# A change to a kernel

A Trainium2 kernel in raw Bass. Each change is traced through the code before it is run; then its result is given, and at the end why.

## The inputs

The reference program's inputs, by name, type and shape:

~~~text
dense_ctx: float32 [2048, 16]
ids: int32 [2048, 39]
tbl_0: float32 [1000, 16]
tbl_1: float32 [125000, 16]
tbl_2: float32 [1250, 16]
tbl_3: float32 [12500, 16]
tbl_4: float32 [125000, 16]
tbl_5: float32 [1000, 16]
tbl_6: float32 [1000, 16]
tbl_7: float32 [125000, 16]
tbl_8: float32 [1250, 16]
tbl_9: float32 [1250, 16]
tbl_10: float32 [125000, 16]
tbl_11: float32 [125000, 16]
tbl_12: float32 [1000, 16]
tbl_13: float32 [12500, 16]
tbl_14: float32 [1250, 16]
tbl_15: float32 [12500, 16]
tbl_16: float32 [1000, 16]
tbl_17: float32 [1000, 16]
tbl_18: float32 [125000, 16]
tbl_19: float32 [1000, 16]
tbl_20: float32 [125000, 16]
tbl_21: float32 [1250, 16]
tbl_22: float32 [12500, 16]
tbl_23: float32 [1250, 16]
tbl_24: float32 [125000, 16]
tbl_25: float32 [1000, 16]
tbl_26: float32 [12500, 16]
tbl_27: float32 [12500, 16]
tbl_28: float32 [1000, 16]
tbl_29: float32 [12500, 16]
tbl_30: float32 [12500, 16]
tbl_31: float32 [1000, 16]
tbl_32: float32 [125000, 16]
tbl_33: float32 [125000, 16]
tbl_34: float32 [1000, 16]
tbl_35: float32 [12500, 16]
tbl_36: float32 [12500, 16]
tbl_37: float32 [12500, 16]
tbl_38: float32 [1000, 16]
W_top1: float32 [272, 512]
b_top1: float32 [512]
W_top2: float32 [512, 256]
b_top2: float32 [256]
W_top3: float32 [256, 1]
L0_rec_w0: float32 [39, 39, 128]
L0_rec_w1: float32 [39, 64, 128]
L0_rec_w2: float32 [39, 64, 128]
L0_rec_b0: float32 [128]
L0_rec_b1: float32 [128]
L0_rec_b2: float32 [128]
~~~

## The kernel

This version passes the check below.

~~~python
import numpy as np
import concourse.bass as bass
from concourse import mybir
from concourse.alu_op_type import AluOpType as ALU
from contextlib import ExitStack
BATCH, FIELDS, DIM = 2048, 39, 16
MAPS = 128
HALF = MAPS // 2
ROWS = 128
GROUPS = BATCH // ROWS
CHAN = DIM // 2
COLS = ROWS * CHAN
BANK = 512
CHUNKS = 2 * GROUPS
SHIFTS = FIELDS // 2 + 1
PER0 = 3
N0 = -(-SHIFTS // PER0)
N1 = -(-FIELDS // 2)
TILES = N1 + N0 + N1
LO = 64
SPLIT = LO + FIELDS
TRIPLE = FIELDS * PER0
PERIODIC = N1 * MAPS
BACK = PERIODIC + TRIPLE + PER0 * (N0 - 1)
PICK_W = BACK + TRIPLE
D1, D2, D3, DENSE = 272, 512, 256, 16
PAIRED = range(0, N1)
SQUARED = range(N1, N1 + N0)
LAST = range(N1 + N0, TILES)
PLAN = "FVFFVFFVFFVFFVFFVFFVFGFGFGFGGVGFGFGGGGGFGVGFGGF"
LAG = 3
SUB = 2
NP, NS = 5, 3
OFFSET = 9
def layer_of(j):
    return 1 if j in PAIRED else 0 if j in SQUARED else 2
def rows_of(j):
    if j in SQUARED:
        u = j - N1
        return FIELDS * min(PER0, SHIFTS - PER0 * u)
    t = j if j in PAIRED else j - N1 - N0
    return HALF * min(2, FIELDS - 2 * t)
def rank(j, kinds):
    return sum(PLAN[i] in kinds for i in range(j))
def earlier(j, kinds, ring):
    mine = rank(j, kinds) % ring
    for i in reversed(range(j)):
        if PLAN[i] in kinds and rank(i, kinds) % ring == mine:
            return 0, i
    for i in reversed(range(TILES)):
        if PLAN[i] in kinds and rank(i, kinds) % ring == mine:
            return 1, i
class Turn:
    def __init__(self, loop, plus):
        self.loop, self.plus = loop, plus
        self.fixed, self.odd = loop is None, plus % 2
    def shift(self, n):
        return Turn(self.loop, self.plus + n)
    def number(self):
        return self.plus
    def real(self):
        return not self.fixed or 0 <= self.plus < CHUNKS
    def count(self, per, plus):
        return self.linear(2 * per, per * self.plus + plus)
    def group(self, per, plus):
        return self.linear(per, per * (self.plus // 2) + plus)
    def linear(self, per, plus):
        return plus if self.fixed else self.loop * per + plus
def turns(engine, emit, loops=GROUPS - 1):
    for j in range(TILES):
        emit(Turn(None, -1), j)
    for p in range(2 * TILES + OFFSET):
        emit(Turn(None, p // TILES), p % TILES)
    with engine.Fori(1, loops) as g:
        for p in range(OFFSET, OFFSET + 2 * TILES):
            emit(Turn(g, p // TILES), p % TILES)
    for p in range(2 * loops * TILES + OFFSET, CHUNKS * TILES + OFFSET):
        emit(Turn(None, p // TILES), p % TILES)
def build(nc, a, out):
    f32, f32r, i32 = mybir.dt.float32, mybir.dt.float32r, mybir.dt.int32
    ACT, AX = mybir.ActivationFunctionType, mybir.AxisListType
    ALL, SPLITS = "FVG", "VG"
    plan_f, plan_r = PLAN.count("F"), TILES - PLAN.count("F")
    first_r = sum(PLAN[j] in SPLITS for j in SQUARED)
    kept = nc.dram_tensor("features", (GROUPS, 128, 2 * ROWS), f32, kind="Internal").ap()
    ctx = ExitStack()
    with ctx:
        def sb(name, shape, dt=f32):
            return ctx.enter_context(nc.sbuf_tensor(name, shape, dt))
        def ps(name, banks):
            return ctx.enter_context(nc.psum_tensor(name, [128, banks * BANK], f32))
        def sem(name):
            return ctx.enter_context(nc.semaphore(name))
        spread = sb("spread", [128, N1, COLS])
        w_plain = sb("w_plain", [128, max(plan_f, 1), MAPS])
        w_high = sb("w_high", [128, max(plan_r, 1), MAPS], f32r)
        w_low = sb("w_low", [128, max(plan_r, 1), MAPS], f32r)
        pick = sb("pick", [SPLIT, PICK_W], f32r)
        ident = sb("ident", [128, 128])
        bias = sb("bias", [128, 3])
        mark = sb("mark", [128, 2])
        rows_id = sb("rows_id", [ROWS, FIELDS], i32)
        landed = sb("landed", [ROWS, FIELDS, DIM])
        rows_x = sb("rows_x", [ROWS, FIELDS, DIM])
        x_split = sb("x_split", [SPLIT, COLS], f32r)
        x_thrice = sb("x_thrice", [TRIPLE, COLS])
        maps1 = sb("maps1", [128, COLS])
        direct01 = sb("direct01", [128, COLS])
        direct2 = sb("direct2", [128, COLS])
        sums = sb("sums", [128, 2, 2, ROWS])
        feat = sb("feat", [128, 2, ROWS])
        prod = sb("prod", [128, NP, COLS])
        if plan_r:
            high = sb("high", [128, NS, COLS], f32r)
            low = sb("low", [128, NS, COLS], f32r)
        zacc = [ps("zacc_a", 2), ps("zacc_b", 2)]
        maps2 = ps("maps2", 2)
        side = [ps("side_a", 1), ps("side_b", 1)]
        s_const = sem("s_const")
        s_wload = sem("s_wload")
        s_zero = sem("s_zero")
        s_prep = sem("s_prep")
        s_fold = sem("s_fold")
        s_ids = sem("s_ids")
        s_mark = sem("s_mark")
        s_gather = sem("s_gather")
        s_rows = sem("s_rows")
        s_side = sem("s_side")
        s_high = sem("s_high")
        s_low = sem("s_low")
        s_thrice = sem("s_thrice")
        s_spread = sem("s_spread")
        s_prod = sem("s_prod")
        s_square = sem("s_square")
        s_round = sem("s_round")
        s_lowv = sem("s_lowv")
        s_lowg = sem("s_lowg")
        s_mm = sem("s_mm")
        s_z0 = sem("s_z0")
        s_z1 = sem("s_z1")
        s_z2 = sem("s_z2")
        s_sum01 = sem("s_sum01")
        s_sum2 = sem("s_sum2")
        s_feat = sem("s_feat")
        s_kept = sem("s_kept")
        s_feats = [sem(f"s_feats{n}") for n in range(4)]
        s_mlp = sem("s_mlp")
        s_dense = sem("s_dense")
        s_dense_c = sem("s_dense_c")
        s_h = sem("s_h")
        s_hc = sem("s_hc")
        s_out = sem("s_out")
        def n_kind(turn, j, kinds):
            at_start = sum(PLAN[i] in kinds for i in SQUARED)
            if turn.fixed and turn.number() < 0:
                return rank(j, kinds) - rank(N1, kinds)
            if turn.fixed and turn.number() == CHUNKS - 1 and j in LAST:
                return turn.count(rank(TILES, kinds), rank(j, kinds))
            return turn.count(rank(TILES, kinds), at_start + rank(j, kinds))
        def n_tile(turn, j):
            return n_kind(turn, j, ALL)
        def n_prod(turn, j):
            return turn.count(2 * N1, j if j in PAIRED else j - N0)
        def n_square(turn, j):
            return turn.shift(1).count(2 * N0, 2 * (j - N1))
        def n_side(turn, use):
            return turn.count(SIDES, use)
        TURN_X, THRICE, SQUARE_X, SPREAD_X = 0, 2, 4, 4 + 2 * N0
        SIDES = SPREAD_X + 2 * N1
        def has(turn, j):
            if j in SQUARED:
                return turn.shift(1).real()
            return turn.real()
        def before(turn, j, kinds, ring):
            back, i = earlier(j, kinds, ring)
            then = turn.shift(-back) if back else turn
            if then.fixed and not has(then, i):
                return before(then, i, kinds, ring) if then.number() >= 0 or i in LAST else None
            return then, i
        def slot(j, kinds, ring):
            return rank(j, kinds) % ring
        staged = spread[:, :, :].rearrange("p t c -> p (t c)")
        st0a = staged[:, 0:N0 * MAPS].rearrange("p (t s) -> p t s", s=MAPS)
        st0b = staged[:, N0 * MAPS:2 * N0 * MAPS].rearrange("p (t s) -> p t s", s=MAPS)
        st1 = staged[:, 2 * N0 * MAPS:(2 * N0 + N1) * MAPS].rearrange("p (t s) -> p t s", s=MAPS)
        st2 = staged[:, (2 * N0 + N1) * MAPS:(2 * N0 + 2 * N1) * MAPS].rearrange("p (t s) -> p t s", s=MAPS)
        st_pick = staged[0:SPLIT, 8192:8192 + PICK_W]
        at = [0]
        def mlp(parts, n):
            at[0] += n
            return staged[0:parts, at[0] - n:at[0]]
        m_w1 = mlp(128, 2 * D2).rearrange("p (t n) -> p t n", t=2)
        m_w1d = mlp(DENSE, D2)
        m_w2 = mlp(128, 4 * D3).rearrange("p (t n) -> p t n", t=4)
        m_w3 = mlp(128, 2)
        m_b1 = mlp(128, 4)
        m_b2 = mlp(128, 2)
        m_dense = mlp(128, GROUPS * DENSE).rearrange("p (g e) -> p g e", e=DENSE)
        m_ctx = mlp(DENSE, BATCH)
        m_h1 = mlp(128, 2 * 4 * BANK).rearrange("p (b t n) -> p b t n", b=2, t=4)
        m_h2 = mlp(128, 2 * 2 * BANK).rearrange("p (b t n) -> p b t n", b=2, t=2)
        m_y = mlp(1, BATCH)
        m_feats = mlp(128, GROUPS * 2 * ROWS).rearrange("p (g w b) -> p g w b", g=GROUPS, w=2)
        def mlp_bank(n, m):
            k = 7 * n + m
            return zacc[k % 4 // 2][:, k % 2 * BANK:(k % 2 + 1) * BANK]
        w0, w1, w2 = a["L0_rec_w0"], a["L0_rec_w1"], a["L0_rec_w2"]
        FULL = N1 - 1
        block = ctx.enter_context(nc.Block())
        @block.sync
        def _(sp):
            ids = a["ids"]
            sp.dma_start(rows_id[:, :], ids[0:ROWS, :]).then_inc(s_ids, 16)
            sp.dma_start(st_pick, a["pick"]).then_inc(s_const, 16)
            sp.dma_start(ident[:, :], a["ident"]).then_inc(s_const, 16)
            for n, b in enumerate(("L0_rec_b0", "L0_rec_b1", "L0_rec_b2")):
                sp.dma_start(bias[:, n:n + 1], a[b].rearrange("(p o) -> p o", o=1)).then_inc(s_const, 16)
            for w, st in ((w1, st1), (w2, st2)):
                flat = w.rearrange("h k s -> (h k) s")
                sp.dma_start(st[:, 0:FULL, :], flat[0:FULL * 128, :].rearrange("(t p) s -> p t s", p=128)
                             ).then_inc(s_wload, 16)
                sp.dma_start(st[0:HALF, FULL, :], flat[FULL * 128:, :]).then_inc(s_wload, 16)
            flat = w0.rearrange("h k s -> (h k) s")
            sp.wait_ge(s_zero, 1)
            for u, s, lo, hi in W0_RUNS:
                f, g = (lo - s) % FIELDS, (lo + PER0 * u) % FIELDS
                for st, start in ((st0a, f * FIELDS + g), (st0b, g * FIELDS + f)):
                    if st is st0b and u == s == 0:
                        continue
                    stop = start + (hi - lo - 1) * (FIELDS + 1) + 1
                    sp.dma_start(st[s * FIELDS + lo:s * FIELDS + hi, u, :], flat[start:stop:FIELDS + 1, :]
                                 ).then_inc(s_wload, 16)
            with sp.Fori(1, GROUPS) as g:
                sp.wait_ge(s_gather, g * (16 * FIELDS))
                sp.dma_start(rows_id[:, :], ids[bass.ds(g * ROWS, ROWS), :]).then_inc(s_ids, 16)
            sp.wait_ge(s_prod, 2 * N1 * CHUNKS)
            wt1, wt2 = a["W_top1"], a["W_top2"]
            loads = [
                (m_w1[0:HALF, 0, :], wt1[HALF:2 * HALF, :]), (m_w1[HALF:128, 0, :], wt1[0:HALF, :]),
                (m_w1[:, 1, :], wt1[MAPS:2 * MAPS, :]), (m_w1d, wt1[2 * MAPS:D1, :]),
                (m_w2, wt2.rearrange("(t p) n -> p t n", p=128)),
                (m_w3, a["W_top3"].rearrange("(t p) o -> p (t o)", p=128)),
                (m_b1, a["b_top1"].rearrange("(t p) -> p t", p=128)),
                (m_b2, a["b_top2"].rearrange("(t p) -> p t", p=128)),
                (m_dense, a["dense_ctx"].rearrange("(g p) e -> p g e", p=128)),
            ]
            assert len(loads) == MLP_LOADS
            PER = BANK // ROWS
            for dst, src in loads:
                sp.dma_start(dst, src, allow_slow_non_contiguous=True).then_inc(s_mlp, 16)
            for n in range(4):
                sp.wait_ge(s_kept, 16 * PER * (n + 1))
                sp.dma_start(m_feats[:, PER * n:PER * (n + 1), :, :].rearrange("p g w b -> p g (w b)"),
                             kept[PER * n:PER * (n + 1), :, :].rearrange("g p c -> p g c")).then_inc(s_feats[n], 16)
            sp.wait_ge(s_hc, 28)
            sp.dma_start(out.rearrange("b o -> o b"), m_y[0:1, :]).then_inc(s_out, 16)
            sp.wait_ge(s_out, 16)
        @block.gpsimd
        def _(pool):
            tables = [a[f"tbl_{f}"] for f in range(FIELDS)]
            nc.gpsimd.memset(mark[:, :], 0.0).then_inc(s_mark, 1)
            def gather(f):
                nc.gpsimd.indirect_dma_start(
                    out=landed[:, f, :], out_offset=None, in_=tables[f],
                    in_offset=bass.IndirectOffsetOnAxis(ap=rows_id[:, f:f + 1], axis=0),
                ).then_inc(s_gather, 16)
            def emit(turn, j):
                if turn.fixed and turn.number() == -1 and j == 0:
                    pool.wait_ge(s_ids, 16)
                    for f in range(FIELDS):
                        gather(f)
                nxt = turn.shift(3 if turn.odd else 2)
                half = FIELDS // 2 + 1
                f = j if turn.odd else half + j
                if nxt.real() and f < (half if turn.odd else FIELDS):
                    if turn.odd and j == 0:
                        pool.wait_ge(s_ids, nxt.group(16, 16))
                        pool.wait_ge(s_rows, nxt.group(1, 0))
                        pool.wait_ge(s_mark, nxt.group(1, 0))
                        nc.gpsimd.tensor_tensor(mark[:, 0:1], mark[:, 0:1], mark[:, 1:2], ALU.add
                                                ).then_inc(s_mark, 1)
                    gather(f)
                if PLAN[j] == "G" and has(turn, j):
                    s = slot(j, SPLITS, NS)
                    p = slot(j, ALL, NP)
                    rows = rows_of(j)
                    pool.wait_ge(s_round, n_kind(turn, j, SPLITS) + 1)
                    was = before(turn, j, SPLITS, NS)
                    if was:
                        pool.wait_ge(s_mm, n_tile(*was) + 1)
                    nc.gpsimd.tensor_tensor(low[0:rows, s, :], prod[0:rows, p, :], high[0:rows, s, :],
                                            ALU.subtract).then_inc(s_lowg, 1)
            turns(pool, emit, GROUPS - 2)
        @block.scalar
        def _(act):
            def take(turn, layer):
                z = zacc[(turn.odd + {1: 0, 0: 1, 2: 0}[layer]) % 2]
                b = bias[:, layer:layer + 1]
                if layer == 2:
                    act.wait_ge(s_mm, n_tile(turn, TILES - 1) + 1)
                    if not turn.fixed or turn.number() > 0:
                        act.wait_ge(s_sum2, turn.count(1, 0))
                    nc.scalar.activation(direct2[:, :], z[:, :], ACT.Relu, bias=b).then_inc(s_z2, 1)
                    return
                if layer == 0:
                    act.wait_ge(s_mm, n_tile(turn, N1 + N0 - 1) + 1)
                    if turn.real():
                        act.wait_ge(s_prod, turn.count(2 * N1, N1))
                        act.wait_ge(s_sum01, turn.count(1, 1))
                    to, keep, s = maps1, HALF, s_z0
                else:
                    act.wait_ge(s_mm, n_tile(turn, N1 - 1) + 1)
                    if not turn.fixed or turn.number() > 0:
                        act.wait_ge(s_prod, turn.count(2 * N1, 0))
                        act.wait_ge(s_sum01, turn.count(1, 0))
                    to, keep, s = maps2, 0, s_z1
                nc.scalar.activation(to[0:HALF, :], z[0:HALF, :], ACT.Relu, bias=b[0:HALF, :])
                nc.scalar.activation(to[HALF:128, :], z[0:HALF, :], ACT.Relu, bias=b[0:HALF, :])
                nc.scalar.activation(direct01[keep:keep + HALF, :], z[HALF:128, :], ACT.Relu,
                                     bias=b[HALF:128, :]).then_inc(s, 1)
            def spread_tile(turn, t):
                nxt = turn.shift(1)
                rows = rows_of(t)
                for hf in range(2):
                    use = SPREAD_X + 2 * t + hf
                    act.wait_ge(s_side, n_side(nxt, use) + 1)
                    if turn.real() and hf == 0:
                        act.wait_ge(s_prod, n_prod(turn, N1 + N0 + t) + 1)
                    nc.scalar.activation(spread[0:rows, t, hf * BANK:(hf + 1) * BANK],
                                         side[use % 2][0:rows, :], ACT.Copy).then_inc(s_spread, 1)
            def emit(turn, j):
                nxt, last = turn.shift(1), turn.shift(-1)
                if turn.fixed and turn.number() == -1 and j == 0:
                    act.wait_ge(s_gather, 16 * FIELDS)
                    nc.scalar.activation(rows_x[:, :, :], landed[:, :, :], ACT.Copy).then_inc(s_rows, 1)
                    act.wait_ge(s_const, 16 * 5)
                    act.wait_ge(s_prep, 1)
                    act.wait_ge(s_zero, 2)
                if PLAN[j] in SPLITS and has(turn, j):
                    s, p, rows = slot(j, SPLITS, NS), slot(j, ALL, NP), rows_of(j)
                    if j in SQUARED:
                        act.wait_ge(s_square, n_square(turn, j) + 2)
                    else:
                        act.wait_ge(s_prod, n_prod(turn, j) + 1)
                    was = before(turn, j, SPLITS, NS)
                    if was:
                        act.wait_ge(s_mm, n_tile(*was) + 1)
                    nc.scalar.activation(high[0:rows, s, :], prod[0:rows, p, :], ACT.Copy
                                         ).then_inc(s_round, 1)
                if nxt.real():
                    if j in (1 + LAG, 3 + LAG):
                        hf = (j - 1 - LAG) // 2
                        act.wait_ge(s_side, n_side(nxt, TURN_X + hf) + 1)
                        nc.scalar.activation(x_split[0:FIELDS, hf * BANK:(hf + 1) * BANK],
                                             side[hf][0:FIELDS, :], ACT.Copy).then_inc(s_high, 1)
                    if j in (8 + LAG, 9 + LAG):
                        hf = j - 8 - LAG
                        act.wait_ge(s_side, n_side(nxt, THRICE + hf) + 1)
                        if turn.real():
                            act.wait_ge(s_square, turn.count(2 * N0, 2 * N0))
                        nc.scalar.activation(x_thrice[:, hf * BANK:(hf + 1) * BANK],
                                             side[hf][0:TRIPLE, :], ACT.Copy).then_inc(s_thrice, 1)
                    if j == N1 + N0 - 1 + LAG:
                        take(turn, 0)
                    t = j - N1 - N0 - LAG
                    if 0 <= t:
                        spread_tile(turn, t)
                if j < LAG and turn.real():
                    spread_tile(last, N1 - LAG + j)
                if j == N1 - 1 + LAG and turn.real():
                    take(turn, 1)
                if j == LAG - 1 and last.real():
                    take(last, 2)
                if j == 12 and not turn.odd and turn.shift(-2).real():
                    before_ = turn.shift(-2)
                    act.wait_ge(s_feat, before_.group(2, 2))
                    act.dma_start(kept[bass.ds(before_.group(1, 0), 1), :, :].rearrange("g p c -> p (g c)"),
                                  feat[:, :, :].rearrange("p w b -> p (w b)")).then_inc(s_kept, 16)
                if j == 40 and not turn.odd and turn.shift(2).real():
                    act.wait_ge(s_gather, turn.group(16 * FIELDS, 2 * 16 * FIELDS))
                    act.wait_ge(s_side, n_side(nxt, TURN_X + 1) + 1)
                    nc.scalar.activation(rows_x[:, :, :], landed[:, :, :], ACT.Copy).then_inc(s_rows, 1)
            turns(act, emit)
            act.wait_ge(s_feat, 2 * GROUPS)
            act.dma_start(kept[GROUPS - 1, :, :], feat[:, :, :].rearrange("p w b -> p (w b)")).then_inc(s_kept, 16)
            act.wait_ge(s_mlp, 16 * MLP_LOADS)
            for n in range(4):
                act.wait_ge(s_dense, n + 1)
                nc.scalar.activation(m_ctx[:, n * BANK:(n + 1) * BANK], side[n % 2][0:DENSE, :], ACT.Copy
                                     ).then_inc(s_dense_c, 1)
            for n in range(4):
                for m in range(7):
                    act.wait_ge(s_h, 7 * n + m + 1)
                    bank = mlp_bank(n, m)
                    if m < 4:
                        nc.scalar.activation(m_h1[:, n % 2, m, :], bank, ACT.Relu, bias=m_b1[:, m:m + 1]
                                             ).then_inc(s_hc, 1)
                    elif m < 6:
                        nc.scalar.activation(m_h2[:, n % 2, m - 4, :], bank, ACT.Relu, bias=m_b2[:, m - 4:m - 3]
                                             ).then_inc(s_hc, 1)
                    else:
                        nc.scalar.activation(m_y[0:1, n * BANK:(n + 1) * BANK], bank[0:1, :], ACT.Copy
                                             ).then_inc(s_hc, 1)
        @block.vector
        def _(dve):
            nc.vector.memset(st0b[:, 0, :], 0.0).then_inc(s_zero, 1)
            nc.vector.memset(x_split[32:64, :].bitcast(f32), 0.0).then_inc(s_zero, 1)
            dve.wait_ge(s_const, 16 * 5)
            nc.vector.tensor_copy(pick[:, :], st_pick)
            dve.wait_ge(s_wload, 16 * N_WLOADS)
            nc.vector.tensor_tensor(st0a[0:TRIPLE, 0:N0 - 1, :], st0a[0:TRIPLE, 0:N0 - 1, :], st0b[0:TRIPLE, 0:N0 - 1, :],
                                    ALU.add)
            tail = rows_of(N1 + N0 - 1)
            nc.vector.tensor_tensor(st0a[0:tail, N0 - 1, :], st0a[0:tail, N0 - 1, :], st0b[0:tail, N0 - 1, :],
                                    ALU.add).then_inc(s_fold, 1)
            dve.wait_ge(s_fold, 1)
            for j in range(TILES):
                rows = rows_of(j)
                src = (st1[0:rows, j, :] if j in PAIRED else st0a[0:rows, j - N1, :] if j in SQUARED
                       else st2[0:rows, j - N1 - N0, :])
                if PLAN[j] == "F":
                    last = nc.vector.tensor_copy(w_plain[0:rows, rank(j, "F"), :], src)
                else:
                    last = nc.vector.tensor_copy(w_high[0:rows, rank(j, SPLITS), :], src)
            last.then_inc(s_fold, 1)
            dve.wait_ge(s_fold, 2)
            for j in range(TILES):
                rows = rows_of(j)
                src = (st1[0:rows, j, :] if j in PAIRED else st0a[0:rows, j - N1, :] if j in SQUARED
                       else st2[0:rows, j - N1 - N0, :])
                if PLAN[j] != "F":
                    r = rank(j, SPLITS)
                    last = nc.vector.tensor_tensor(w_low[0:rows, r, :], src, w_high[0:rows, r, :], ALU.subtract)
            if plan_r:
                last.then_inc(s_fold, 1)
                dve.wait_ge(s_fold, 3)
            nc.vector.memset(sums[:, :, :, :], 0.0).then_inc(s_prep, 1)
            def low_part(turn, j):
                s, p, rows = slot(j, SPLITS, NS), slot(j, ALL, NP), rows_of(j)
                dve.wait_ge(s_round, n_kind(turn, j, SPLITS) + 1)
                was = before(turn, j, SPLITS, NS)
                if was:
                    dve.wait_ge(s_mm, n_tile(*was) + 1)
                nc.vector.tensor_tensor(low[0:rows, s, :], prod[0:rows, p, :], high[0:rows, s, :],
                                        ALU.subtract).then_inc(s_lowv, 1)
            def product(turn, j):
                rows = rows_of(j)
                to = prod[0:rows, slot(j, ALL, NP), :]
                was = before(turn, j, ALL, NP)
                if was:
                    k = PLAN[was[1]]
                    if k == "F":
                        dve.wait_ge(s_mm, n_tile(*was) + 1)
                    else:
                        dve.wait_ge(s_lowv if k == "V" else s_lowg, n_kind(*was, k) + 1)
                if j in SQUARED:
                    u, nxt = j - N1, turn.shift(1)
                    if u == 0:
                        dve.wait_ge(s_thrice, nxt.count(2, 2))
                    for hf in range(2):
                        use = SQUARE_X + 2 * u + hf
                        dve.wait_ge(s_side, n_side(nxt, use) + 1)
                        nc.vector.tensor_tensor(to[:, hf * BANK:(hf + 1) * BANK], side[use % 2][0:rows, :],
                                                x_thrice[0:rows, hf * BANK:(hf + 1) * BANK], ALU.mult
                                                ).then_inc(s_square, 1)
                    return
                t = j if j in PAIRED else j - N1 - N0
                if j in PAIRED:
                    if t == 0:
                        dve.wait_ge(s_z0, turn.count(1, 1))
                    dve.wait_ge(s_spread, turn.count(2 * N1, 2 * t + 2))
                elif t == 0:
                    dve.wait_ge(s_z1, turn.count(1, 1))
                maps = maps1 if j in PAIRED else maps2
                nc.vector.tensor_tensor(to, spread[0:rows, t, :], maps[0:rows, :], ALU.mult).then_inc(s_prod, 1)
            def channel_sum(turn, which):
                src, ready, done = ((direct01, s_z1, s_sum01), (direct2, s_z2, s_sum2))[which]
                dve.wait_ge(ready, turn.count(1, 1))
                if not turn.odd and (not turn.fixed or turn.number() > 0):
                    dve.wait_ge(s_feat, turn.count(1, 0))
                nc.vector.tensor_reduce(sums[:, which, turn.odd, :],
                                        src[:, :].rearrange("p (d b) -> p b d", b=ROWS), AX.X, ALU.add
                                        ).then_inc(done, 1)
            def feature(turn, which):
                dve.wait_ge((s_sum01, s_sum2)[which], turn.count(1, 1))
                if which == 0 and (not turn.fixed or turn.number() > 1):
                    dve.wait_ge(s_kept, turn.group(16, 0))
                nc.vector.tensor_tensor(feat[:, which, :],
                                        sums[:, which, 0, :], sums[:, which, 1, :], ALU.add).then_inc(s_feat, 1)
            def emit(turn, j):
                nxt, last = turn.shift(1), turn.shift(-1)
                if has(turn, j):
                    product(turn, j)
                then, i = (turn, j - SUB) if j >= SUB else (last, j - SUB + TILES)
                if PLAN[i] == "V" and has(then, i):
                    low_part(then, i)
                if nxt.real() and j in (7, 8):
                    hf = j - 7
                    dve.wait_ge(s_high, nxt.count(2, hf + 1))
                    nc.vector.tensor_tensor(x_split[LO:SPLIT, hf * BANK:(hf + 1) * BANK], side[hf][0:FIELDS, :],
                                            x_split[0:FIELDS, hf * BANK:(hf + 1) * BANK], ALU.subtract
                                            ).then_inc(s_low, 1)
                if turn.real() and j == N1 + LAG + 2:
                    channel_sum(turn, 0)
                if turn.real() and turn.odd and j == N1 + LAG + 4:
                    feature(turn, 0)
                if last.real() and j == LAG + 2:
                    channel_sum(last, 1)
                if last.real() and last.odd and j == LAG + 4:
                    feature(last, 1)
            turns(dve, emit)
        @block.tensor
        def _(pe):
            def contract(turn, j):
                layer = layer_of(j)
                z = zacc[(turn.odd + {1: 0, 0: 1, 2: 0}[layer]) % 2]
                rows = rows_of(j)
                of = {1: PAIRED, 0: SQUARED, 2: LAST}[layer]
                first, last = j == of[0], j == of[-1]
                if first and layer == 1:
                    pe.wait_ge(s_z0, turn.count(1, 1))
                    if not turn.fixed or turn.number() > 0:
                        pe.wait_ge(s_z1, turn.count(1, 0))
                if first and layer == 0 and turn.real():
                    if not turn.fixed or turn.number() > 0:
                        pe.wait_ge(s_z2, turn.count(1, 0))
                if first and layer == 2:
                    pe.wait_ge(s_z1, turn.count(1, 1))
                def mm(hf, w, x, start, stop):
                    return nc.tensor.matmul(z[:, hf * BANK:(hf + 1) * BANK], w, x[:, hf * BANK:(hf + 1) * BANK],
                                            start=start, stop=stop)
                if PLAN[j] == "F":
                    if j in SQUARED:
                        pe.wait_ge(s_square, n_square(turn, j) + 2)
                    else:
                        pe.wait_ge(s_prod, n_prod(turn, j) + 1)
                    x = prod[0:rows, slot(j, ALL, NP), :]
                    for hf in range(2):
                        done = mm(hf, w_plain[0:rows, rank(j, "F"), :], x, first, last)
                else:
                    s, r = slot(j, SPLITS, NS), rank(j, SPLITS)
                    wh, wl = w_high[0:rows, r, :], w_low[0:rows, r, :]
                    pe.wait_ge(s_round, n_kind(turn, j, SPLITS) + 1)
                    for hf in range(2):
                        mm(hf, wl, high[0:rows, s, :], first, False)
                    for hf in range(2):
                        mm(hf, wh, high[0:rows, s, :], False, False)
                    k = PLAN[j]
                    pe.wait_ge(s_lowv if k == "V" else s_lowg, n_kind(turn, j, k) + 1)
                    for hf in range(2):
                        done = mm(hf, wh, low[0:rows, s, :], False, last)
                done.then_inc(s_mm, 1)
            def side_work(turn, j):
                nxt = turn.shift(1)
                if not nxt.real():
                    return
                xh = [x_split[:, hf * BANK:(hf + 1) * BANK] for hf in range(2)]
                if j in (1, 3):
                    hf = (j - 1) // 2
                    if hf == 0:
                        pe.wait_ge(s_rows, nxt.group(1, 1))
                    if turn.real():
                        pe.wait_ge(s_spread, turn.count(2 * N1, 2 * N1 - 1 + hf))
                    for d in range(CHAN // 2):
                        done = nc.tensor.matmul(side[hf][0:FIELDS, d * ROWS:(d + 1) * ROWS],
                                                rows_x[:, :, nxt.odd * CHAN + hf * CHAN // 2 + d], ident[:, :],
                                                start=d == 0, stop=d == CHAN // 2 - 1, skip_group_check=True)
                    done.then_inc(s_side, 1)
                if j in (8, 9):
                    hf = j - 8
                    pe.wait_ge(s_low, nxt.count(2, hf + 1))
                    nc.tensor.matmul(side[hf][0:TRIPLE, :],
                                     pick[:, BACK:BACK + TRIPLE], xh[hf],
                                     start=True, stop=True).then_inc(s_side, 1)
                u = j - N1 + 3
                if 0 <= u < N0:
                    sel = pick[:, PERIODIC + PER0 * u:PERIODIC + PER0 * u + TRIPLE]
                    for hf in range(2):
                        if u == 0:
                            pe.wait_ge(s_thrice, nxt.count(2, hf + 1))
                        else:
                            pe.wait_ge(s_square, nxt.count(2 * N0, 2 * u - 1 + hf))
                        nc.tensor.matmul(side[hf][0:TRIPLE, :], sel, xh[hf],
                                         start=True, stop=True).then_inc(s_side, 1)
                t = j - N1 - N0
                if 0 <= t:
                    for hf in range(2):
                        if t == 0:
                            pe.wait_ge(s_square, nxt.count(2 * N0, 2 * N0 - 1 + hf))
                        else:
                            pe.wait_ge(s_spread, nxt.count(2 * N1, 2 * t - 1 + hf))
                        nc.tensor.matmul(side[hf][:, :], pick[:, t * MAPS:(t + 1) * MAPS], xh[hf],
                                         start=True, stop=True).then_inc(s_side, 1)
            def emit(turn, j):
                if turn.fixed and turn.number() == -1 and j == 0:
                    pe.wait_ge(s_const, 16 * 5)
                    pe.wait_ge(s_prep, 1)
                if has(turn, j):
                    contract(turn, j)
                side_work(turn, j)
            turns(pe, emit)
            pe.wait_ge(s_mlp, 16 * MLP_LOADS)
            for n in range(4):
                if n >= 2:
                    pe.wait_ge(s_dense_c, n - 1)
                for g in range(4):
                    done = nc.tensor.matmul(side[n % 2][0:DENSE, g * ROWS:(g + 1) * ROWS], m_dense[:, 4 * n + g, :],
                                            ident[:, :], start=g == 0, stop=g == 3, skip_group_check=True)
                done.then_inc(s_dense, 1)
            pe.wait_ge(s_z2, CHUNKS)
            for n in range(4):
                cols = slice(n * BANK, (n + 1) * BANK)
                x = m_feats[:, n * BANK // ROWS:(n + 1) * BANK // ROWS, :, :]
                for m in range(7):
                    k = 7 * n + m
                    if m == 0:
                        pe.wait_ge(s_dense_c, n + 1)
                        pe.wait_ge(s_feats[n], 16)
                    if m in (4, 6):
                        pe.wait_ge(s_hc, k)
                    elif k >= 4:
                        pe.wait_ge(s_hc, k - 3)
                    bank = mlp_bank(n, m)
                    if m < 4:
                        ms = slice(m * 128, (m + 1) * 128)
                        nc.tensor.matmul(bank, m_w1[:, 0, ms], x[:, :, 0, :], start=True, stop=False)
                        nc.tensor.matmul(bank, m_w1[:, 1, ms], x[:, :, 1, :], start=False, stop=False)
                        done = nc.tensor.matmul(bank, m_w1d[:, ms], m_ctx[:, cols], start=False, stop=True)
                    elif m < 6:
                        ms = slice((m - 4) * 128, (m - 3) * 128)
                        for q in range(4):
                            done = nc.tensor.matmul(bank, m_w2[:, q, ms], m_h1[:, n % 2, q, :],
                                                    start=q == 0, stop=q == 3)
                    else:
                        for q in range(2):
                            done = nc.tensor.matmul(bank[0:1, :], m_w3[:, q:q + 1], m_h2[:, n % 2, q, :],
                                                    start=q == 0, stop=q == 1)
                    done.then_inc(s_h, 1)
MLP_LOADS = 9
def w0_runs():
    runs = []
    for j in range(SHIFTS):
        u, s = divmod(j, PER0)
        cuts = sorted({0, s, FIELDS - PER0 * u, FIELDS})
        runs += [(u, s, lo, hi) for lo, hi in zip(cuts, cuts[1:])]
    return runs
W0_RUNS = w0_runs()
N_WLOADS = 4 + 2 * len(W0_RUNS) - sum(u == s == 0 for u, s, _, _ in W0_RUNS)
def selections():
    pick = np.zeros((SPLIT, PICK_W), np.float32)
    for at in (0, LO):
        for f in range(FIELDS):
            pick[at + f, f * HALF:(f + 1) * HALF] = 1.0
            pick[at + f, PERIODIC + f:BACK:FIELDS] = 1.0
            for s in range(PER0):
                pick[at + f, BACK + s * FIELDS + (f + s) % FIELDS] = 1.0
    return pick
def kernel(**inputs):
    import concourse.bacc as _bacc
    from concourse.bass_utils import run_bass_kernel_spmd as _run
    nc = _bacc.Bacc("TRN2", target_bir_lowering=False, num_devices=1)
    arrays, args = {}, {}
    given = {name: np.ascontiguousarray(x) for name, x in inputs.items()}
    given["pick"] = selections()
    given["ident"] = np.eye(128, dtype=np.float32)
    for name, x in given.items():
        arrays[f"in_{name}"] = x
        args[name] = nc.dram_tensor(f"in_{name}", x.shape, mybir.dt.from_np(x.dtype), kind="ExternalInput").ap()
    out = nc.dram_tensor("out", (BATCH, 1), mybir.dt.float32, kind="ExternalOutput").ap()
    build(nc, args, out)
    return _run(nc, [arrays], core_ids=[0]).results[0]["out"]
~~~

## The check

Each version is built for the chip and then run in the instruction-level simulator with its race detector on. The run must end, and the outputs must be finite and agree with the reference within bounds. A version can fail by a data race, a semaphore race, a deadlock, NaN or inf, wrong values, a read of memory that it has not written, or a refusal by the build. The simulator fills memory that was never written with NaN and refuses most reads of bytes that still belong to an earlier tile. The race detector takes semaphore waits and drains, with what follows from them, as order. Queue order serves between TensorE's matmuls and transposes, except in the row-tile case below; on another engine it does not order a compute instruction's write after an earlier compute instruction's read, whatever the distance. It also counts as data races, when nothing orders them, two engines on one PSUM bank and 32-partition quadrant, reads included; two matmuls from different row tiles of one tiling mode into one bank and quadrant; and two Pool instructions in which different Q7 cores both read or both write the same 16 partitions, the cores being counted from each operand's start partition. A wait on an engine's compute instruction covers its earlier compute instructions. Most reads of SBUF or PSUM bytes last written under another tensor's name are refused, padding included.

## Change 1, to the kernel above

~~~diff
--- before.py
+++ after.py
@@ -30,7 +30,7 @@
 PLAN = "FVFFVFFVFFVFFVFFVFFVFGFGFGFGGVGFGFGGGGGFGVGFGGF"
 LAG = 3
 SUB = 2
-NP, NS = 5, 3
+NP, NH, NL, LATE, LZ = 5, 3, 3, 2, 4
 OFFSET = 9
 def layer_of(j):
     return 1 if j in PAIRED else 0 if j in SQUARED else 2
@@ -111,8 +111,8 @@
         feat = sb("feat", [128, 2, ROWS])
         prod = sb("prod", [128, NP, COLS])
         if plan_r:
-            high = sb("high", [128, NS, COLS], f32r)
-            low = sb("low", [128, NS, COLS], f32r)
+            high = sb("high", [128, NH, COLS], f32r)
+            low = sb("low", [128, NL, COLS], f32r)
         zacc = [ps("zacc_a", 2), ps("zacc_b", 2)]
         maps2 = ps("maps2", 2)
         side = [ps("side_a", 1), ps("side_b", 1)]
@@ -157,8 +157,32 @@
             if turn.fixed and turn.number() == CHUNKS - 1 and j in LAST:
                 return turn.count(rank(TILES, kinds), rank(j, kinds))
             return turn.count(rank(TILES, kinds), at_start + rank(j, kinds))
-        def n_tile(turn, j):
-            return n_kind(turn, j, ALL)
+        def n_tile(turn, j, plus=0):
+            if turn.fixed and turn.number() < 0:
+                return j - N1 + plus
+            missing = N0 if turn.fixed and turn.number() == CHUNKS - 1 and j in LAST else 0
+            return turn.count(TILES, N0 + LATE + j - missing + plus)
+        def n_late(turn, j):
+            return n_tile(turn, j, LATE)
+        def tail(of):
+            split = [j for j in of if PLAN[j] in SPLITS]
+            return split[-1] if split and split[-1] + LATE >= of[-1] else None
+        def n_whole(turn, of):
+            end = tail(of)
+            extra = 1 + (0 if end is None else end + LATE - of[-1])
+            return n_tile(turn, of[-1], extra)
+        def step_back(turn, j, n):
+            for _ in range(n):
+                j -= 1
+                if j < 0:
+                    turn, j = turn.shift(-1), TILES - 1
+                    if turn.fixed and turn.number() < 0:
+                        return None
+                while not has(turn, j):
+                    j -= 1
+                    if j < 0:
+                        return None
+            return turn, j
         def n_prod(turn, j):
             return turn.count(2 * N1, j if j in PAIRED else j - N0)
         def n_square(turn, j):
@@ -281,14 +305,13 @@
                                                 ).then_inc(s_mark, 1)
                     gather(f)
                 if PLAN[j] == "G" and has(turn, j):
-                    s = slot(j, SPLITS, NS)
-                    p = slot(j, ALL, NP)
-                    rows = rows_of(j)
+                    h, s = slot(j, SPLITS, NH), slot(j, SPLITS, NL)
+                    p, rows = slot(j, ALL, NP), rows_of(j)
                     pool.wait_ge(s_round, n_kind(turn, j, SPLITS) + 1)
-                    was = before(turn, j, SPLITS, NS)
+                    was = before(turn, j, SPLITS, NL)
                     if was:
-                        pool.wait_ge(s_mm, n_tile(*was) + 1)
-                    nc.gpsimd.tensor_tensor(low[0:rows, s, :], prod[0:rows, p, :], high[0:rows, s, :],
+                        pool.wait_ge(s_mm, n_late(*was) + 1)
+                    nc.gpsimd.tensor_tensor(low[0:rows, s, :], prod[0:rows, p, :], high[0:rows, h, :],
                                             ALU.subtract).then_inc(s_lowg, 1)
             turns(pool, emit, GROUPS - 2)
         @block.scalar
@@ -297,19 +320,19 @@
                 z = zacc[(turn.odd + {1: 0, 0: 1, 2: 0}[layer]) % 2]
                 b = bias[:, layer:layer + 1]
                 if layer == 2:
-                    act.wait_ge(s_mm, n_tile(turn, TILES - 1) + 1)
+                    act.wait_ge(s_mm, n_whole(turn, LAST))
                     if not turn.fixed or turn.number() > 0:
                         act.wait_ge(s_sum2, turn.count(1, 0))
                     nc.scalar.activation(direct2[:, :], z[:, :], ACT.Relu, bias=b).then_inc(s_z2, 1)
                     return
                 if layer == 0:
-                    act.wait_ge(s_mm, n_tile(turn, N1 + N0 - 1) + 1)
+                    act.wait_ge(s_mm, n_whole(turn, SQUARED))
                     if turn.real():
                         act.wait_ge(s_prod, turn.count(2 * N1, N1))
                         act.wait_ge(s_sum01, turn.count(1, 1))
                     to, keep, s = maps1, HALF, s_z0
                 else:
-                    act.wait_ge(s_mm, n_tile(turn, N1 - 1) + 1)
+                    act.wait_ge(s_mm, n_whole(turn, PAIRED))
                     if not turn.fixed or turn.number() > 0:
                         act.wait_ge(s_prod, turn.count(2 * N1, 0))
                         act.wait_ge(s_sum01, turn.count(1, 0))
@@ -337,15 +360,17 @@
                     act.wait_ge(s_prep, 1)
                     act.wait_ge(s_zero, 2)
                 if PLAN[j] in SPLITS and has(turn, j):
-                    s, p, rows = slot(j, SPLITS, NS), slot(j, ALL, NP), rows_of(j)
+                    h, p, rows = slot(j, SPLITS, NH), slot(j, ALL, NP), rows_of(j)
                     if j in SQUARED:
                         act.wait_ge(s_square, n_square(turn, j) + 2)
                     else:
                         act.wait_ge(s_prod, n_prod(turn, j) + 1)
-                    was = before(turn, j, SPLITS, NS)
+                    was = before(turn, j, SPLITS, NH)
                     if was:
+                        k = PLAN[was[1]]
+                        act.wait_ge(s_lowv if k == "V" else s_lowg, n_kind(*was, k) + 1)
                         act.wait_ge(s_mm, n_tile(*was) + 1)
-                    nc.scalar.activation(high[0:rows, s, :], prod[0:rows, p, :], ACT.Copy
+                    nc.scalar.activation(high[0:rows, h, :], prod[0:rows, p, :], ACT.Copy
                                          ).then_inc(s_round, 1)
                 if nxt.real():
                     if j in (1 + LAG, 3 + LAG):
@@ -360,16 +385,16 @@
                             act.wait_ge(s_square, turn.count(2 * N0, 2 * N0))
                         nc.scalar.activation(x_thrice[:, hf * BANK:(hf + 1) * BANK],
                                              side[hf][0:TRIPLE, :], ACT.Copy).then_inc(s_thrice, 1)
-                    if j == N1 + N0 - 1 + LAG:
+                    if j == N1 + N0 - 1 + LZ:
                         take(turn, 0)
                     t = j - N1 - N0 - LAG
                     if 0 <= t:
                         spread_tile(turn, t)
                 if j < LAG and turn.real():
                     spread_tile(last, N1 - LAG + j)
-                if j == N1 - 1 + LAG and turn.real():
+                if j == N1 - 1 + LZ and turn.real():
                     take(turn, 1)
-                if j == LAG - 1 and last.real():
+                if j == LZ - 1 and last.real():
                     take(last, 2)
                 if j == 12 and not turn.odd and turn.shift(-2).real():
                     before_ = turn.shift(-2)
@@ -436,12 +461,13 @@
                 dve.wait_ge(s_fold, 3)
             nc.vector.memset(sums[:, :, :, :], 0.0).then_inc(s_prep, 1)
             def low_part(turn, j):
-                s, p, rows = slot(j, SPLITS, NS), slot(j, ALL, NP), rows_of(j)
+                h, s = slot(j, SPLITS, NH), slot(j, SPLITS, NL)
+                p, rows = slot(j, ALL, NP), rows_of(j)
                 dve.wait_ge(s_round, n_kind(turn, j, SPLITS) + 1)
-                was = before(turn, j, SPLITS, NS)
+                was = before(turn, j, SPLITS, NL)
                 if was:
-                    dve.wait_ge(s_mm, n_tile(*was) + 1)
-                nc.vector.tensor_tensor(low[0:rows, s, :], prod[0:rows, p, :], high[0:rows, s, :],
+                    dve.wait_ge(s_mm, n_late(*was) + 1)
+                nc.vector.tensor_tensor(low[0:rows, s, :], prod[0:rows, p, :], high[0:rows, h, :],
                                         ALU.subtract).then_inc(s_lowv, 1)
             def product(turn, j):
                 rows = rows_of(j)
@@ -500,13 +526,13 @@
                     nc.vector.tensor_tensor(x_split[LO:SPLIT, hf * BANK:(hf + 1) * BANK], side[hf][0:FIELDS, :],
                                             x_split[0:FIELDS, hf * BANK:(hf + 1) * BANK], ALU.subtract
                                             ).then_inc(s_low, 1)
-                if turn.real() and j == N1 + LAG + 2:
+                if turn.real() and j == N1 + LZ + 2:
                     channel_sum(turn, 0)
-                if turn.real() and turn.odd and j == N1 + LAG + 4:
+                if turn.real() and turn.odd and j == N1 + LZ + 4:
                     feature(turn, 0)
-                if last.real() and j == LAG + 2:
+                if last.real() and j == LZ + 2:
                     channel_sum(last, 1)
-                if last.real() and last.odd and j == LAG + 4:
+                if last.real() and last.odd and j == LZ + 4:
                     feature(last, 1)
             turns(dve, emit)
         @block.tensor
@@ -516,7 +542,7 @@
                 z = zacc[(turn.odd + {1: 0, 0: 1, 2: 0}[layer]) % 2]
                 rows = rows_of(j)
                 of = {1: PAIRED, 0: SQUARED, 2: LAST}[layer]
-                first, last = j == of[0], j == of[-1]
+                first, last = j == of[0], j == of[-1] and tail(of) is None
                 if first and layer == 1:
                     pe.wait_ge(s_z0, turn.count(1, 1))
                     if not turn.fixed or turn.number() > 0:
@@ -538,18 +564,24 @@
                     for hf in range(2):
                         done = mm(hf, w_plain[0:rows, rank(j, "F"), :], x, first, last)
                 else:
-                    s, r = slot(j, SPLITS, NS), rank(j, SPLITS)
-                    wh, wl = w_high[0:rows, r, :], w_low[0:rows, r, :]
+                    h, r = slot(j, SPLITS, NH), rank(j, SPLITS)
                     pe.wait_ge(s_round, n_kind(turn, j, SPLITS) + 1)
                     for hf in range(2):
-                        mm(hf, wl, high[0:rows, s, :], first, False)
+                        mm(hf, w_low[0:rows, r, :], high[0:rows, h, :], first, False)
                     for hf in range(2):
-                        mm(hf, wh, high[0:rows, s, :], False, False)
-                    k = PLAN[j]
-                    pe.wait_ge(s_lowv if k == "V" else s_lowg, n_kind(turn, j, k) + 1)
-                    for hf in range(2):
-                        done = mm(hf, wh, low[0:rows, s, :], False, last)
-                done.then_inc(s_mm, 1)
+                        done = mm(hf, w_high[0:rows, r, :], high[0:rows, h, :], False, False)
+                return done
+            def contract_low(turn, j):
+                layer, rows, k = layer_of(j), rows_of(j), PLAN[j]
+                z = zacc[(turn.odd + {1: 0, 0: 1, 2: 0}[layer]) % 2]
+                s, r = slot(j, SPLITS, NL), rank(j, SPLITS)
+                last = j == tail({1: PAIRED, 0: SQUARED, 2: LAST}[layer])
+                pe.wait_ge(s_lowv if k == "V" else s_lowg, n_kind(turn, j, k) + 1)
+                for hf in range(2):
+                    cols = slice(hf * BANK, (hf + 1) * BANK)
+                    done = nc.tensor.matmul(z[:, cols], w_high[0:rows, r, :], low[0:rows, s, cols],
+                                            start=False, stop=last)
+                return done
             def side_work(turn, j):
                 nxt = turn.shift(1)
                 if not nxt.real():
@@ -596,7 +628,19 @@
                     pe.wait_ge(s_const, 16 * 5)
                     pe.wait_ge(s_prep, 1)
                 if has(turn, j):
-                    contract(turn, j)
+                    done = contract(turn, j)
+                    then = step_back(turn, j, LATE)
+                    if then and PLAN[then[1]] in SPLITS:
+                        done = contract_low(*then)
+                    done.then_inc(s_mm, 1)
+                if turn.fixed and (turn.number(), j) in ((-1, SQUARED[-1]), (CHUNKS - 1, TILES - 1)):
+                    for i in range(j - LATE + 1, j + 1):
+                        if PLAN[i] in SPLITS:
+                            done = contract_low(turn, i)
+                        else:
+                            done = nc.tensor.matmul(zacc[1 if j in SQUARED else 0][0:1, 0:1], ident[0:1, 0:1], ident[0:1, 0:1],
+                                                    start=True, stop=True)
+                        done.then_inc(s_mm, 1)
                 side_work(turn, j)
             turns(pe, emit)
             pe.wait_ge(s_mlp, 16 * MLP_LOADS)
~~~

### Trace

1. Hunks in order.
- `NS` gives way to `NH=3, NL=3, LATE=2, LZ=4`; `high` and `low` keep three slots each.
- `n_tile` gets a new base; `n_late`, `tail`, `n_whole` and `step_back` are new. `n_tile`, `n_late` and `n_whole` index `s_mm`.
- Pool's low part waits on `n_late`.
- ACT `take` waits on `n_whole`; ACT's write of `high` also waits on `s_lowv`/`s_lowg`; the takes move from `LAG` to `LZ`.
- DVE `low_part` waits on `n_late`; channel sums and features move by one step.
- PE `contract` drops its low matmuls. `contract_low` runs them `LATE` tiles later, and a flush with dummy matmuls into `zacc` comes after (-1, 26) and (31, 46).

2. Constants. N1=20, N0=7, TILES=47, CHUNKS=32. PAIRED is 0..19, SQUARED 20..26, LAST 27..46. In `PLAN`, 19 is V, 25 is G, 26 is F, 45 is G, 46 is F. `tail` therefore gives 19, 25 and 45. `n_whole` adds 3 for PAIRED (1+19+2-19), 2 for SQUARED (1+25+2-26) and 2 for LAST (1+45+2-46).

3. First trip, turn -1. Tiles 20..26 give `s_mm` 1..7. `step_back` for 20 and 21 reaches `return None`. The flush then gives 8 (low of 25) and 9 (dummy). `take(turn, 0)` waits on `n_tile(26, 2)` = 26-20+2 = 8, exactly the low of 25. Turn 0, tile 0 makes 10, and the formula gives 7+2+0+1 = 10. The counts agree.

4. Does the first dummy hurt? Layer 0 of turn -1 has `turn.odd` = 1, so it lives in `zacc[0]`; the dummy goes to `zacc[1]`, unused until layer 0 of turn 0 starts there with `start=True`. `ident` is covered by `pe.wait_ge(s_const, 16 * 5)`. Harmless.

5. Middle trip. In turn t, tile j's increment brings `s_mm` to 47t+10+j. Low of 19 runs with tile 21, count 47t+31; `n_whole(PAIRED)` = 47t+9+19+3 = 47t+31. PE reaches tile 21 without needing `s_z1` of this turn, because layer 0 asks only for `s_z2`, `turn.count(1, 0)`. ACT then takes layer 1 at j=23, and tile 27's `s_z1` wait is met. Low of 25 runs with tile 27, count 47t+37 = 47t+9+26+2. Low of 45 runs with the next turn's tile 0, count 47(t+1)+10 = 47t+57 = 47t+9+46+2. All three takes cover their groups.

6. Are the rings safe? There are 25 split tiles, so rank 24 (tile 45) and rank 0 (tile 1) share slot 0. `earlier` finds tile 45 for tile 1. High waits on the low part and `n_tile + 1`, which cover both readers of `high`. Low of 1 waits on `n_late(45)+1` = the next tile 0's increment, which does not need low of 1. In the dense stretch 27..30, low of 30 waits on tile 29, whose PE work needs high of 29 and low of 27. No cycle there. `prod` slots are still freed by the low part, which follows `s_round`.

7. PSUM grouping in the middle: low of 18/19 goes to `zacc[odd]` while SQUARED starts in the other accumulator, so no `start` clears an open group. Low of 25 goes into `zacc[odd+1]` while LAST begins in `zacc[odd]` after `s_z1`. Separate banks, so that closes.

8. Last trip, turn 31. It is a fixed turn, and `has(turn, j)` is false for SQUARED because `turn.shift(1)` is 32. PE goes from tile 19 straight to tile 27. After turn 30, `s_mm` is 47·31+9; tiles 0..19 bring it to 47·31+29. Where does low of 19 run now? `step_back(31, 27, 2)`: the first step lands on 26 and skips down to 19, the second lands on 18. So tile 27 pairs with 18 (F, no low), and tile 28 pairs with 19. Low of 19 is issued only after the contracts of 27 and 28, bringing the count to 47·31+31.

9. What does ACT wait for? `take(turn, 1)` runs at j=23 of turn 31 with `act.wait_ge(s_mm, n_whole(turn, PAIRED))` = `n_tile(31, 19, 3)`. Tile 19 is not in LAST, so `missing` is 0 and the value is 47·31+31, that is tile 28's increment. Its `s_z1` increment is the 32nd.

10. What does PE wait for before that? In `contract(31, 27)`, `if first and layer == 2: pe.wait_ge(s_z1, turn.count(1, 1))` asks for 32. PE stands there with `s_mm` at 47·31+29. ACT needs 47·31+31, and both missing increments lie behind PE's wait. Can anything else raise `s_z1`? Only layer-1 takes do, one per turn 0..31, and the 32nd is the blocked one. Can the flush help? It fires at (-1, 26) and (31, 46) only, the latter far behind the stuck wait. DVE stops too: `product(31, 27)` waits on the same `s_z1`. The cycle is closed on every schedule.

11. Remaining places. The last dummy writes `zacc[0]` after turn 30's layer-2 take; tile 27's `s_z1` wait would order it behind that ACT read. `missing` for LAST in turn 31 matches: tile 27 would be 9+27-7+1 = 30 after 47·31. In the Vector block, `tail = rows_of(...)` is local to that function and does not shadow the one PE uses. Dummy operands are f32 in SBUF writing PSUM, legal for TensorE, and all matmuls start at partition 0, so no second row tile arises.

12. Weighing. Up to turn 30 every wait traced matches an increment, and no race or stale read came up. In turn 31 the missing SQUARED tiles push low of 19 behind tile 27, while tile 27 waits for the take that needs it. The Trainium skill's page on debugging hangs names an unsatisfiable set of semaphore waits as a usual cause of a kernel hang, and this is one. The forecast is a deadlock between PE and ACT in the last chunk.

Verdict before the run: it deadlocks (chance of passing: 3 in 100).

### Result

The version deadlocked.

~~~text
DeadlockException: Deadlock detected!
simulate(): machine quiescent with 6 timeline(s) still parked — deadlock:
  Core 0: ACT waits for PE, PE waits for ACT.
  The program has branches, so an instruction said to be still to come may never run.
  Core 0: ACT is stuck at I-3018 (EventSemaphore, just before kernel.py:340): s_mm (Sem119) is 1486 and must be >= 1488. PE I-7404 (Matmult, kernel.py:556) would add 1, but comes 4 instructions after I-7400, where PE is stuck; 21 more instructions would add to it.
  Core 0: PE is stuck at I-7400 (EventSemaphore, just before kernel.py:556): s_z1 (Sem121) is 31 and must be >= 32. ACT I-3021 (Activation, kernel.py:342) would add 1, but comes 3 instructions after I-3018, where ACT is stuck.
  Core 0: SP is stuck at I-180 (DMACopy, kernel.py:274): s_prod (Sem114) is 1260 and must be >= 1280. DVE I-4649 (TensorTensor, kernel.py:501) would add 1, but comes 2 instructions after I-4646, where DVE is stuck; 19 more instructions would add to it.
  Core 0: DVE is stuck at I-4646 (TensorReduce, kernel.py:507): s_z1 (Sem121) is 31 and must be >= 32. ACT I-3021 (Activation, kernel.py:342) would add 1, but comes 3 instructions after I-3018, where ACT is stuck.
  Core 0: PL is stuck at I-1172 (EventSemaphore, just before kernel.py:314): s_round (Sem116) is 785 and must be >= 786. ACT I-3025 (Activation, kernel.py:373) would add 1, but comes 5 instructions after I-3018, where ACT is stuck; 14 more instructions would add to it.
~~~

## Trying a fix

Steps 8 to 10 found this fault. ACT's parked wait for `s_mm` >= 1488 is 47·31+31, PE stands at 1486 before tile 27, and its `s_z1` needs 32. The repair must issue low of 19 before that wait, once only, and recount LAST in turn 31.

~~~diff
--- before.py
+++ after.py
@@ -161,5 +161,5 @@
             if turn.fixed and turn.number() < 0:
                 return j - N1 + plus
-            missing = N0 if turn.fixed and turn.number() == CHUNKS - 1 and j in LAST else 0
+            missing = N0 - LATE if turn.fixed and turn.number() == CHUNKS - 1 and j in LAST else 0
             return turn.count(TILES, N0 + LATE + j - missing + plus)
         def n_late(turn, j):
@@ -179,8 +179,6 @@
                     if turn.fixed and turn.number() < 0:
                         return None
-                while not has(turn, j):
-                    j -= 1
-                    if j < 0:
-                        return None
+                if not has(turn, j):
+                    return None
             return turn, j
         def n_prod(turn, j):
@@ -634,5 +632,6 @@
                         done = contract_low(*then)
                     done.then_inc(s_mm, 1)
-                if turn.fixed and (turn.number(), j) in ((-1, SQUARED[-1]), (CHUNKS - 1, TILES - 1)):
+                if turn.fixed and (turn.number(), j) in ((-1, SQUARED[-1]), (CHUNKS - 1, PAIRED[-1]),
+                                                         (CHUNKS - 1, TILES - 1)):
                     for i in range(j - LATE + 1, j + 1):
                         if PLAN[i] in SPLITS:
~~~

The flush after (31, 19) raises `s_mm` to 1487 by a dummy and 1488 by low of 19, so the take can run. `step_back` stops at missing tiles, so 27 and 28 repeat nothing. Tile 27 brings 1489, as `missing` = 5 gives. The new dummy writes `zacc[0]`; tile 19's `s_round` wait puts it after ACT's take of turn 30. The final take needs 47·31+52, the last low. A hidden fault in the tail remains the risk. Chance of passing: 90 in 100.

The patched version passed the check.

The run confirms that all turns and the new flush pass the simulator's check; the patched version was not run on a chip. The patch cures the fault: low of 19 is issued once, before the wait that depends on it. It gives up the deferral of that one low part in turn 31 and adds one dummy matmul there. The three hunks were tested only together, so none is proven alone.

## Why change 1 failed

The rule comes from the code: a wait for a count cannot be met when the remaining increments come after another engine's wait that needs the first waiter to go on. Before the change `contract` ran the low matmuls of tile 19 ahead of that tile's own increment. The take therefore waited on nothing later than tile 19, whether or not SQUARED tiles followed. A chip would hang likewise, as the Trainium skill's page on debugging hangs says of unsatisfiable waits.

The trace in hindsight. Steps 8 to 10 decided it.

Step 10 is false in the place where DVE stops. The message has DVE at a TensorReduce, which is `channel_sum(turn, 0)` at j = N1+LZ+2 = 26; it waits on the same `s_z1` and comes before `product(31, 27)`, which DVE never reaches. The cycle between PE and ACT is untouched by this. Step 7 speaks of a low of 18, but tile 18 is F and has none; only the low of 19 counts there. The match of `missing` in step 11 holds for the failing version: 9+27-7+1 is 30, which without the added flush is tile 27's increment. In the patched version the flush adds two, and `missing` falls by two.

The first run reported no fault before the cycle, but it did not reach the last dummy of step 11. The run of the patched version did reach it and reported nothing.

To carry over. When matmuls are deferred by some tiles in a software pipeline, count the semaphore in every turn where tiles are missing, and check that the engine which issues the deferred work does so before any wait of its own that depends on that work's consumer.
